# A change to a kernel

A Trainium2 kernel in raw Bass. Each change is traced through the code before it is run; then its result is given, and at the end why.

## The inputs

From the reference program:

~~~python
kernel_name = 'mk_seq_preln_d4_jaxref_r8_61da82'
~~~

The reference program's inputs, by name, type and shape:

~~~text
L0_attn_x: float32 [4, 512, 128]
L0_attn_Wq: float32 [128, 128]
L0_attn_Wk: float32 [128, 128]
L0_attn_Wv: float32 [256, 128]
L0_attn_Wg: float32 [256, 128]
L0_attn_Wgk1: float32 [32, 128]
L0_attn_Wgk2: float32 [128, 32]
L0_attn_bgk2: float32 [128]
L0_attn_Wout: float32 [128, 256]
L0_attn_rms_w: float32 [64]
L0_ffn_w_gate: float32 [16, 128]
L0_ffn_w1_e: float32 [16, 64, 128]
L0_ffn_w3_e: float32 [16, 64, 128]
L0_ffn_w2_e: float32 [16, 128, 64]
L0_ffn_w1_s: float32 [128, 128]
L0_ffn_w3_s: float32 [128, 128]
L0_ffn_w2_s: float32 [128, 128]
L1_attn_q_a: float32 [16, 128, 64]
L1_attn_q_b: float32 [16, 64, 8]
L1_attn_k_a: float32 [16, 128, 64]
L1_attn_k_b: float32 [16, 64, 8]
L1_attn_v_w: float32 [128, 128]
L1_attn_v_b: float32 [128]
L1_attn_o_w: float32 [128, 128]
L1_attn_o_b: float32 [128]
L1_ffn_up: float32 [8, 256, 128]
L1_ffn_gate: float32 [8, 256, 128]
L1_ffn_down: float32 [8, 128, 256]
L1_ffn_router: float32 [8, 128]
L1_ffn_w_up_s: float32 [256, 128]
L1_ffn_w_gate_s: float32 [256, 128]
L1_ffn_w_down_s: float32 [128, 256]
L2_attn_ln1_g: float32 [128]
L2_attn_ln1_b: float32 [128]
L2_attn_ln2_g: float32 [128]
L2_attn_ln2_b: float32 [128]
L2_attn_ca_sub_w: float32 [2, 384, 128]
L2_attn_ca_Wl_w: float32 [1, 2]
L2_attn_ca_W_w: float32 [384, 128]
L2_attn_ca_B_w: float32 [384, 128]
L2_attn_ca_sub_b: float32 [2, 384]
L2_attn_ca_Wl_b: float32 [1, 2]
L2_attn_ca_W_b: float32 [384]
L2_attn_ca_B_b: float32 [384]
L2_attn_cp_sub_w: float32 [2, 128, 128]
L2_attn_cp_Wl_w: float32 [1, 2]
L2_attn_cp_W_w: float32 [128, 128]
L2_attn_cp_B_w: float32 [128, 128]
L2_attn_cp_sub_b: float32 [2, 128]
L2_attn_cp_Wl_b: float32 [1, 2]
L2_attn_cp_W_b: float32 [128]
L2_attn_cp_B_b: float32 [128]
L2_attn_cf_sub_w: float32 [2, 512, 128]
L2_attn_cf_Wl_w: float32 [1, 2]
L2_attn_cf_W_w: float32 [512, 128]
L2_attn_cf_B_w: float32 [512, 128]
L2_attn_cf_sub_b: float32 [2, 512]
L2_attn_cf_Wl_b: float32 [1, 2]
L2_attn_cf_W_b: float32 [512]
L2_attn_cf_B_b: float32 [512]
L2_attn_cm_sub_w: float32 [2, 128, 512]
L2_attn_cm_Wl_w: float32 [1, 2]
L2_attn_cm_W_w: float32 [128, 512]
L2_attn_cm_B_w: float32 [128, 512]
L2_attn_cm_sub_b: float32 [2, 128]
L2_attn_cm_Wl_b: float32 [1, 2]
L2_attn_cm_W_b: float32 [128]
L2_attn_cm_B_b: float32 [128]
L2_ffn_w1_w: float32 [512, 128]
L2_ffn_w1_s: float32 [512]
L2_ffn_w2_w: float32 [512, 128]
L2_ffn_w2_s: float32 [512]
L2_ffn_h1_w: float32 [512, 512]
L2_ffn_h1_s: float32 [512]
L2_ffn_h2_w: float32 [512, 512]
L2_ffn_h2_s: float32 [512]
L2_ffn_w3_w: float32 [128, 512]
L2_ffn_w3_s: float32 [128]
L3_attn_Wq: float32 [1024, 128]
L3_attn_bq: float32 [1024]
L3_attn_Wk: float32 [1024, 128]
L3_attn_bk: float32 [1024]
L3_attn_Wv: float32 [1024, 128]
L3_attn_bv: float32 [1024]
L3_attn_Wo: float32 [128, 1024]
L3_attn_bo: float32 [128]
L3_ffn_wg: float32 [128, 8]
L3_ffn_w1: float32 [8, 128, 512]
L3_ffn_b1: float32 [8, 512]
L3_ffn_w2: float32 [8, 512, 128]
L3_ffn_b2: float32 [8, 128]
~~~

## The kernel

This version passes the check below. Parts that the changes do not touch are left out, as marked.

~~~python
from contextlib import ExitStack
import concourse.bass as bass
from concourse import mybir
import numpy as np
STAGES = (0, 1, 2, 3, 4, 5, 6, 7)
ALU = mybir.AluOpType
ACT = mybir.ActivationFunctionType
AX = mybir.AxisListType
F32 = mybir.dt.float32
F32R = mybir.dt.float32r
BF16 = mybir.dt.bfloat16
U32 = mybir.dt.uint32
P = 128
B, S, D = 4, 512, 128
TPC = S // P
# ... lines 16 to 32 left out
    def wait(self, n=None):
# ... lines 34 to 39 left out
class Shared:
    def __init__(self, nc, ctx, weights, extra):
# ... lines 42 to 47 left out
        self.sems, self.old_sems, self.fresh, self.stale = ExitStack(), ExitStack(), [], []
# ... lines 49 to 60 left out
    def stage_over(self):
        self.old_sems.close()
        self.old_sems, self.sems = self.sems, ExitStack()
# ... lines 64 to 71 left out
    def spare(self, ctx, name, stage, n):
# ... lines 73 to 78 left out
        return ctx.enter_context(self.nc.sbuf_tensor(name, [P, n], F32))[:, :]
# ... lines 80 to 97 left out
    def __init__(self, sh, ctx, tag, ps=None, src=None, keep=None, affine=None, split=False):
# ... lines 99 to 103 left out
        self.sh, self.ps, self.keep, self.affine = sh, ps, keep, affine
# ... lines 105 to 203 left out
class SplitWeights:
    def __init__(self, sh, ctx, tag, pieces):
        self.nc, self.tag, self.pieces, self.parts = sh.nc, tag, pieces, []
        for n, piece in enumerate(pieces):
            self.parts.append([ctx.enter_context(sh.nc.sbuf_tensor(f"{tag}_w{n}_{m}", [P, piece.shape[1]], F32R))
                               for m in ("hi", "lo")])
        self.s_hi, self.s_lo = sh.sem(f"{tag}_w_hi_ready"), sh.sem(f"{tag}_w_lo_ready")
    def scalar(self, which=None):
        for n in which or range(len(self.pieces)):
            self.nc.scalar.copy(self.parts[n][0][:, :], self.pieces[n]).then_inc(self.s_hi, 1)
# ... lines 214 to 218 left out
def ranks(nc, st, rank, s, before, gt, eq, parts=(0, 1, 2)):
# ... lines 220 to 242 left out
def gated_linear_attention(sh, stage, heads=4, dk=32, dv=64, rank=32, gate_norm=32.0, rms_eps=1e-5):
# ... lines 244 to 249 left out
    with ExitStack() as ctx:
        sb = lambda m, shape, dt=F32: ctx.enter_context(nc.sbuf_tensor(f"{tag}_{m}", shape, dt))
        sem = lambda m: sh.sem(f"{tag}_{m}")
        bank = lambda m, n=1: ctx.enter_context(nc.psum_tensor(f"{tag}_{m}", [P, n, S], F32))
# ... lines 254 to 275 left out
        turn = sb("wait_carrier", [P, 1])
# ... lines 277 to 290 left out
        s_y, s_x = sem("y_ready"), sem("x_updated")
# ... lines 292 to 322 left out
        part = lambda k: slice(k * TPC * heads // 2, (k + 1) * TPC * heads // 2)
# ... lines 324 to 335 left out
        block = ctx.enter_context(nc.Block())
        @block.sync
        def _(sp):
            sh.load_next(sp, stage)
            for c in range(B):
                if c < 2:
                    sp.wait_ge(s_cleared, c + 1)
                sp.wait_ge(s_qk, 2 * c + 1)
                for h in range(heads):
                    rows = slice(h * dk, (h + 1) * dk)
                    sp.dma_start(qx[rows, c % 2, h, :], qT[rows, c % 2, :]).then_inc(s_qx[c % 2], 16)
# ... lines 347 to 407 left out
        def _(pe):
# ... lines 409 to 524 left out
            def project_out(c):
# ... lines 526 to 532 left out
                last.then_inc(s_y, 1)
# ... lines 534 to 539 left out
            def project_half(k):
# ... lines 541 to 547 left out
                last.then_inc(s_y, 1)
# ... lines 549 to 581 left out
        def _(act):
# ... lines 583 to 651 left out
            def turned_o(c):
                act.wait_ge(s_ogT, c + 1)
                if c:
                    act.wait_ge(s_y, c)
                for k in range(2):
                    nc.scalar.copy(ogT[:, k, :], ps_o[:, k, :]).then_inc(s_ogTs, 1)
            def turned_half(k):
                act.wait_ge(s_ogT, B + k)
                if k == 0:
                    act.wait_ge(s_y, B - 1)
# ... lines 662 to 704 left out
        def _(dve):
# ... lines 706 to 722 left out
            def gate_input(c):
                dve.wait_ge(s_zp, c + 1)
                nc.vector.tensor_tensor(by_chunk(z[:, :]), by_chunk(odd_bank("z", c)),
                                        w["bgk2"].unsqueeze(1).broadcast_to([P, TPC, P]), ADD).then_inc(s_z, 1)
# ... lines 727 to 827 left out
            def gated(c):
# ... lines 829 to 831 left out
                nc.vector.tensor_tensor(by_head(og[:, :, :]),
                                        ps_o[:, :, :].rearrange("p k (i h e) -> p (k i h) e", h=heads, e=dv),
                                        rrms[:, :].unsqueeze(2).broadcast_to([P, TPC * heads, dv]), MUL).then_inc(s_on, 1)
# ... lines 835 to 837 left out
            def residual(c):
                dve.wait_ge(s_y, c + 1)
                nc.vector.tensor_tensor(sh.x[:, tiles(c), :], sh.x[:, tiles(c), :],
                                        odd_bank("y", c).rearrange("p (t d) -> p t d", t=TPC), ADD).then_inc(s_x, 1)
# ... lines 842 to 859 left out
            def residual_half(k):
                dve.wait_ge(s_y, B + k)
                ts = slice((B - 1) * TPC + k * TPC // 2, (B - 1) * TPC + (k + 1) * TPC // 2)
                nc.vector.tensor_tensor(sh.x[:, ts, :], sh.x[:, ts, :],
                                        odd_bank("y", B - 1, k).rearrange("p (t d) -> p t d", t=TPC)[:, two(k), :],
                                        ADD).then_inc(s_x, 1)
# ... lines 866 to 920 left out
def route_groups(nc, st, part, s, comb, before, gt, eq, small, groups=4, top_groups=2, top=4):
# ... lines 922 to 947 left out
    if part in (2, 3, 4):
# ... lines 949 to 958 left out
def routed_ffn(sh, stage, n_exp, f_exp, f_shared, score_func, route, part_steps):
# ... lines 960 to 965 left out
    K, LAG, DEEP = 3 * n_exp, 3, 4
    with ExitStack() as ctx:
        sb = lambda n, shape, dt=F32: ctx.enter_context(nc.sbuf_tensor(f"{tag}_{n}", shape, dt))
        sem = lambda n: sh.sem(f"{tag}_{n}")
        bank = lambda n, shape=(P, S), dt=F32: ctx.enter_context(nc.psum_tensor(f"{tag}_{n}", list(shape), dt))
# ... lines 971 to 974 left out
        ps_route = bank("route")
# ... lines 976 to 983 left out
        hidden = sb("hidden", [P, DEEP, S])
# ... lines 985 to 988 left out
        parts = parts_wide[:, :, 0:K].rearrange("p t (a e) -> p t a e", a=3)
# ... lines 990 to 995 left out
        before = sb("before", [P, n_exp, n_exp], BF16)
# ... lines 997 to 1003 left out
        s_gated, s_hidden = sem("gated_done"), sem("hidden_ready")
        s_hi, s_lo = sem("hidden_hi_ready"), sem("hidden_lo_ready")
        s_down, s_yT, s_turned, s_x = sem("down_done"), sem("yT_copied"), sem("y_turned"), sem("x_updated")
        block = ctx.enter_context(nc.Block())
# ... lines 1008 to 1013 left out
        def _(sp):
            sh.load_next(sp, stage)
        @block.gpsimd
        def _(pool):
            nc.gpsimd.memset(pick[:, :], 0.0).then_inc(s_pick, 1)
            for part in range(3):
                pool.wait_ge(s_pick, part + 1)
                nc.gpsimd.affine_select(out=pick[:, :], in_=pick[:, :], compare_op=ALU.not_equal, fill=1.0,
                                        base=-part * n_exp, pattern=[[-1, n_exp]],
                                        channel_multiplier=1).then_inc(s_pick, 1)
            make_before(nc, pool, before, n_exp, s_before)
            ln.rstd_of(pool, 0)
            split.gpsimd(pool, range(2))
            ln.rstd_of(pool, 1)
            ln.rstd_of(pool, 2)
            split.gpsimd(pool, range(2, 3))
            ln.rstd_of(pool, 3)
            split.gpsimd(pool, range(3, 6))
            for n in range(total):
                if n % UPP == 0 and n < units - 2 * UPP:
                    block_no = n // UPP + 2
                    split.gpsimd(pool, range(3 * block_no, 3 * block_no + 3))
                pool.wait_ge(s_hi, n + 1)
                nc.gpsimd.tensor_tensor(hid_lo[:, n % DEEP, :], hidden[:, n % DEEP, :],
                                        hid_hi[:, n % DEEP, :].bitcast(F32), ALU.subtract).then_inc(s_lo, 1)
        @block.tensor
        def _(pe):
# ... lines 1041 to 1048 left out
            def gate_up(n):
                c, u = divmod(n, units)
                if n >= 2:
                    pe.wait_ge(s_hidden, n - 1)
# ... lines 1053 to 1072 left out
            def turn_parts(c):
# ... lines 1074 to 1076 left out
                if c >= 2:
                    pe.wait_ge(s_x, c - 1)
# ... lines 1079 to 1081 left out
            def down(n):
                c, u = divmod(n, units)
                pe.wait_ge(s_lo, n + 1)
                if n == 0:
                    pe.wait_ge(ln.ready, B)
                if u == 0 and c >= 1:
                    pe.wait_ge(s_yT, c)
                us = slice(u % UPP * P, (u % UPP + 1) * P)
                if c == 0 and u % UPP == 0:
                    pe.wait_ge(split.s_lo, u // UPP * 3 + 3)
                w_hi, w_lo = split.parts[u // UPP * 3 + 2]
                nc.tensor.matmul(ps_yT[:, :], w_hi[:, us], hid_hi[:, n % DEEP, :], start=(u == 0), stop=False)
                nc.tensor.matmul(ps_yT[:, :], w_lo[:, us], hid_hi[:, n % DEEP, :], start=False, stop=False)
                nc.tensor.matmul(ps_yT[:, :], w_hi[:, us], hid_lo[:, n % DEEP, :], start=False,
                                 stop=(u == units - 1)).then_inc(s_down, 1)
# ... lines 1097 to 1122 left out
        def _(act):
# ... lines 1124 to 1134 left out
            def high(n):
                act.wait_ge(s_hidden, n + 1)
                if n >= DEEP:
                    act.wait_ge(s_down, n - DEEP + 1)
                nc.scalar.copy(hid_hi[:, n % DEEP, :], hidden[:, n % DEEP, :]).then_inc(s_hi, 1)
            def take_y(c):
                act.wait_ge(s_down, (c + 1) * units)
# ... lines 1142 to 1161 left out
        def _(dve):
# ... lines 1163 to 1171 left out
            def update(c):
                dve.wait_ge(s_turned, c + 1)
                nc.vector.tensor_tensor(sh.x[:, tiles(c), :], sh.x[:, tiles(c), :],
                                        ps_route[:, :].rearrange("p (t d) -> p t d", t=TPC), ALU.add).then_inc(s_x, 1)
# ... lines 1176 to 1181 left out
            nc.vector.tensor_copy(sel[:, :, :].rearrange("p u f -> p (u f)").rearrange("p (e f) -> p e f", e=n_exp),
                                  pick[:, :].unsqueeze(2).broadcast_to([P, n_exp, f_exp])).then_inc(s_sel, 1)
# ... lines 1184 to 1192 left out
            for n in range(total):
# ... lines 1194 to 1197 left out
                if u < n_shared:
                    nc.vector.tensor_tensor(hidden[:, n % DEEP, :], silu[:, n % 2, :], ps_up[n % 2][:, :],
                                            ALU.mult).then_inc(s_hidden, 1)
                else:
# ... lines 1202 to 1204 left out
                    nc.vector.tensor_tensor(hidden[:, n % DEEP, :], gated[:, n % 2, :], ps_comb[n % 2][:, :],
                                            ALU.mult).then_inc(s_hidden, 1)
# ... lines 1207 to 1216 left out
def ternary_ffn(sh, stage, hid=512):
    nc, w, tag = sh.nc, sh.w(stage), f"s{stage}"
    n = hid // P
    with ExitStack() as ctx:
        sb = lambda m, shape, dt=F32: ctx.enter_context(nc.sbuf_tensor(f"{tag}_{m}", shape, dt))
        sem = lambda m: sh.sem(f"{tag}_{m}")
        bank = lambda m, shape=(P, S): ctx.enter_context(nc.psum_tensor(f"{tag}_{m}", list(shape), F32))
        ps_a = [bank(f"a{i}") for i in range(2)]
        ps_b = [bank(f"b{i}") for i in range(2)]
        ps_y = [bank(f"y{i}", (P, TPC, D)) for i in range(2)]
        ps_t = [bank(f"t{i}") for i in range(2)]
# ... lines 1228 to 1240 left out
        s_y, s_x = sem("y_summed"), sem("x_updated")
# ... lines 1242 to 1246 left out
        block = ctx.enter_context(nc.Block())
        @block.sync
        def _(sp):
            sh.load_next(sp, stage)
            if clear:
                sp.wait_ge(s_empty, 3)
                sp.dma_start(sh.disp[0:SLOTS7].rearrange("(p r) d -> p r d", p=P), empty[:, :, :]).then_inc(
                    sh.slots_cleared, 16)
                sp.dma_start(sh.outs[0:2 * T].rearrange("(p r) d -> p r d", p=P), empty[:, :, 0:D]).then_inc(
                    sh.slots_cleared, 16)
                sp.wait_ge(sh.slots_cleared, 32)
        @block.gpsimd
        def _(pool):
            ln.rstd_of(pool, 0)
            split.gpsimd(pool, range(2 + n))
            for c in range(B):
                if c == 2 and clear:
                    nc.gpsimd.iota(empty_i[:, :], pattern=[[1, SLOTS7 // P]], base=T,
                                   channel_multiplier=SLOTS7 // P).then_inc(s_empty, 1)
                    nc.gpsimd.memset(empty[:, :, 0:D], 0.0).then_inc(s_empty, 1)
                    pool.wait_ge(s_empty, 2)
                    nc.gpsimd.tensor_copy(empty[:, :, D], empty_i[:, :]).then_inc(s_empty, 1)
                if c + 1 < B:
                    ln.rstd_of(pool, c + 1)
                for i, h in enumerate((h0, h1)):
                    if c == 0 and i == 1:
                        split.gpsimd(pool, range(2 + n, 2 + 2 * n))
                    for k in range(n):
                        pool.wait_ge(s_hi[i], c * n + k + 1)
                        nc.gpsimd.tensor_tensor(lo[i][:, k, :], h[:, k, :], hi[i][:, k, :].bitcast(F32),
                                                ALU.subtract).then_inc(s_lo[i], 1)
        @block.tensor
        def _(pe):
            pe.sem_inc(s_p1, 1)
            pe.sem_inc(s_y, 1)
# ... lines 1282 to 1284 left out
            for c in range(B):
# ... lines 1286 to 1321 left out
                pe.wait_ge(s_x, 1 + c)
# ... lines 1323 to 1328 left out
                last.then_inc(s_y, 1)
        @block.scalar
        def _(act):
            act.wait_ge(sh.wsem[stage], 16)
            split.scalar(range(2))
            ln.copied(act, 0)
            split.scalar(range(2, 2 + n))
            for c in range(B):
                for f in range(n):
                    act.wait_ge(s_up, c * n + f + 1)
                    nc.scalar.activation(silu[:, f % 2, :], ps_a[f % 2][:, :], ACT.Silu,
                                         scale=w["w1_s"][:, f:f + 1]).then_inc(s_silu, 1)
                if c + 1 < B:
                    ln.copied(act, c + 1)
                if c == 0:
                    split.scalar(range(2 + n, 2 + 2 * n))
                for s_sum, first, ps, out, scale, s_out in ((s_p1, 1, ps_a, h1, w["h1_s"], s_h1),
                                                            (s_p2, 0, ps_b, h2, w["h2_s"], s_h2)):
                    for f in range(n):
                        act.wait_ge(s_sum, first + c * n + f + 1)
                        if s_out is s_h2 and f == 0:
                            act.wait_ge(s_y, 1 + c)
                        nc.scalar.activation(out[:, f, :], ps[f % 2][:, :], ACT.Gelu,
                                             scale=scale[:, f:f + 1]).then_inc(s_out, 1)
        @block.vector
        def _(dve):
            dve.sem_inc(s_h0, 1)
            dve.sem_inc(s_x, 1)
# ... lines 1357 to 1366 left out
            for c in range(B):
# ... lines 1368 to 1385 left out
                dve.wait_ge(s_y, 1 + c + 1)
                nc.vector.tensor_tensor(sh.x[:, tiles(c), :], sh.x[:, tiles(c), :], ps_y[0][:, :, :],
                                        ALU.add).then_inc(s_x, 1)
QUADS = H8 // 4
# ... lines 1390 to 1420 left out
        for name, lag, part in TEMPLATE:
# ... lines 1422 to 1431 left out
def causal_attention(sh, stage, ctx, ln, probs, p1, p2, po, pm, wst, qk_bias, s_wst, wv, wo, v_bias, o_bias, scale,
# ... lines 1433 to 1458 left out
    s_oT, s_oTs, s_y, s_x = sem("o_transposed"), sem("oT_in_sbuf"), sem("y_ready"), sem("x_updated")
# ... lines 1460 to 1463 left out
    block = ctx.enter_context(nc.Block())
# ... lines 1465 to 1470 left out
    def _(sp):
        if extra:
            sp.dma_start(extra[0], extra[1]).then_inc(extra[2], 16)
        sh.load_next(sp, stage)
    @block.gpsimd
    def _(pool):
# ... lines 1477 to 1490 left out
        for c in range(B):
            ts = slice(c * TPC, (c + 1) * TPC)
            nc.gpsimd.tensor_tensor(resid[:, ts, :], resid[:, ts, :],
                                    o_bias.unsqueeze(1).broadcast_to([P, TPC, D]), ALU.add).then_inc(s_bias, 1)
# ... lines 1495 to 1511 left out
        if hs is not None:
            for c in range(B):
                ts = slice(c * TPC, (c + 1) * TPC)
                pool.wait_ge(s_x, c + 1)
                nc.gpsimd.tensor_tensor(sh.x[:, ts, :], sh.x[:, ts, :], hs[:, ts, :], ALU.add)
    @block.tensor
    def _(pe):
# ... lines 1519 to 1587 left out
        def turn(q):
            pe.wait_ge(s_oq, q + 1)
            for i in range(TPC):
                last = nc.tensor.transpose(po[:, i * P:(i + 1) * P], oq[:, i * P:(i + 1) * P], sh.ident[:, :])
            last.then_inc(s_turn, 1)
# ... lines 1593 to 1598 left out
        def project_out(item):
# ... lines 1600 to 1602 left out
            last.then_inc(s_y, 1)
# ... lines 1604 to 1624 left out
    def _(act):
        before_scalar(act)
        act.wait_ge(s_setup, SETUP)
        for item in plan:
            if item[0] in ("q", "k"):
                q, k = item[1], "qk".index(item[0])
                g = q % QUADS
                act.wait_ge(s_proj, 2 * q + k + 1)
                if q:
                    act.wait_ge(s_stack, 2 * (q - 1) + k + 1)
                nc.scalar.activation(low[:, k, :], pm[:, :], ACT.Identity, bias=low_bias[:, k, g:g + 1],
                                     scale=sel[:, k:k + 1]).then_inc(s_low, 1)
            elif item[0] == "exp_done":
                _, q, r = item
                n = EXPS * q + r
                act.wait_ge(s_sc, n + 1)
                if r == 0 and q >= 2:
                    act.wait_ge(s_pv, q - 1)
                if r < 4:
                    nc.scalar.activation(probs[:, q % 2, r, :], p2[n % 2][:, :], ACT.Exp, scale=scale).then_inc(s_exp, 1)
                else:
                    half = slice((r - 4) * S, (r - 3) * S)
                    nc.scalar.activation(probs[:, q % 2, 4, half].rearrange("p (b n) -> p b n", b=2),
                                         p2[n % 2][:, :].rearrange("p (b n) -> p b n", b=2)[:, :, 0:2 * P],
                                         ACT.Exp, scale=scale).then_inc(s_exp, 1)
            elif item[0] == "pv_done":
                act.wait_ge(s_pv, item[1] + 1)
                nc.scalar.copy(oq[:, :], po[:, :]).then_inc(s_oq, 1)
            elif item[0] == "oT_done":
                act.wait_ge(s_oT, item[1] + 1)
                nc.scalar.copy(oT, pm[:, :]).then_inc(s_oTs, 1)
    @block.vector
    def _(dve):
# ... lines 1658 to 1670 left out
        else:
            st.did(nc.vector.tensor_copy(bias[:, 0, :], qk_bias[:, 0:QUADS]))
            st.then(nc.vector.tensor_tensor(bias[:, 1, :], qk_bias[:, QUADS:2 * QUADS],
                                            one[:, :].broadcast_to([P, QUADS]), ALU.add))
# ... lines 1675 to 1681 left out
        for item in plan:
# ... lines 1683 to 1689 left out
            elif item[0] == "v_done":
# ... lines 1691 to 1694 left out
                nc.vector.tensor_tensor(v32[:, c % 2, :, :, 0:HD8],
                                        pm[:, :].rearrange("p (i h d) -> p i h d", i=TPC, h=H8),
                                        v_bias.rearrange("p (h d) -> p h d", h=H8).unsqueeze(1).broadcast_to(
# ... lines 1698 to 1716 left out
            elif item[0] == "norm":
# ... lines 1718 to 1725 left out
                nc.vector.tensor_tensor(
                    o[:, :, 32 * g:32 * g + 32].rearrange("p t (x d) -> p t x d", x=4), quad[:, :, :, 0:HD8],
                    recip[:, :, :].unsqueeze(3).broadcast_to([P, TPC, 4, HD8]), ALU.mult).then_inc(s_norm, 1)
            elif item[0] == "y_done":
                d = item[1]
                dve.wait_ge(s_y, d + 1)
                dve.wait_ge(s_bias, d + 1)
                ts = slice(d * TPC, (d + 1) * TPC)
                nc.vector.tensor_tensor(resid[:, ts, :], resid[:, ts, :],
                                        pm[:, :].rearrange("p (t d) -> p t d", t=TPC), ALU.add).then_inc(s_x, 1)
def low_rank_attention(sh, stage):
    nc, w, tag = sh.nc, sh.w(stage), f"s{stage}"
    R = 64
    with ExitStack() as ctx:
        bank = lambda m, shape=(P, S): ctx.enter_context(nc.psum_tensor(f"{tag}_{m}", list(shape), F32))
# ... lines 1741 to 1748 left out
        def factors_tensor(pe):
            for k in range(2):
                rows = slice(k * R, (k + 1) * R)
# ... lines 1752 to 1757 left out
        def factors_scalar(act):
            act.wait_ge(s_zero, 2)
            for k in range(2):
                act.wait_ge(s_prod, k + 1)
                nc.scalar.copy(wst[0][:, k, :, 0:3, :], p2[k][:, 0:D].rearrange("p (h d) -> p h d", h=H8).unsqueeze(
                    2).broadcast_to([P, H8, 3, HD8])).then_inc(s_whi, 1)
            ln.scalar(act)
        def weights_vector(dve):
            ln.vector(dve)
            dve.wait_ge(sh.wsem[stage], 16)
            for k in range(2):
                dve.wait_ge(s_whi, k + 1)
                nc.vector.tensor_tensor(wst[1][:, k, :, 0:3, :],
                                        p2[k][:, 0:D].rearrange("p (h d) -> p h d", h=H8).unsqueeze(2).broadcast_to(
# ... lines 1772 to 1785 left out
def generated_attention(sh, stage):
    nc, w, tag = sh.nc, sh.w(stage), f"s{stage}"
    width = sum(n for _, n in L2_SEGMENTS)
    with ExitStack() as ctx:
        bank = lambda m, shape=(P, S): ctx.enter_context(nc.psum_tensor(f"{tag}_{m}", list(shape), F32))
# ... lines 1791 to 1806 left out
        def three_times(k):
            return gen["ca_w"][:, k * D:(k + 1) * D].rearrange("p (h d) -> p h d", h=H8).unsqueeze(
                2).broadcast_to([P, H8, 3, HD8])
# ... lines 1810 to 1822 left out
        def tanh_scalar(act):
# ... lines 1824 to 1826 left out
            for k, (name, m) in enumerate(L2_SEGMENTS):
                for i, sub in enumerate((w["sub0"], sub1)):
# ... lines 1829 to 1856 left out
def generated_mlp(sh, stage, hid=512):
# ... lines 1858 to 1860 left out
    with ExitStack() as ctx:
        sb = lambda m, shape, dt=F32: ctx.enter_context(nc.sbuf_tensor(f"{tag}_{m}", shape, dt))
        sem = lambda m: sh.sem(f"{tag}_{m}")
        bank = lambda m, shape=(P, S): ctx.enter_context(nc.psum_tensor(f"{tag}_{m}", list(shape), F32))
        ps_h = [bank(f"h{i}") for i in range(4)]
        ps_y = [bank(f"y{i}", (P, TPC, D)) for i in range(2)]
        ps_t = [bank(f"t{i}") for i in range(2)]
        ln = LayerNorm(sh, ctx, tag, ps_t, src=sh.hs, affine=(w["ln2_g"], w["ln2_b"]))
        h = sb("h", [P, 4, S])
        s_h, s_gelu, s_y, s_x, s_bias = (sem("h_summed"), sem("h_ready"), sem("y_summed"), sem("x_updated"),
                                         sem("bias_added"))
        block = ctx.enter_context(nc.Block())
        @block.gpsimd
        def _(pool):
            for c in range(B):
                ln.rstd_of(pool, c)
            for c in range(B):
                pool.wait_ge(ln.s_xn, (c + 1) * TPC)
                ts = slice(c * TPC, (c + 1) * TPC)
                nc.gpsimd.tensor_tensor(sh.x[:, ts, :], sh.x[:, ts, :],
                                        gen["cm_b"].unsqueeze(1).broadcast_to([P, TPC, D]), ALU.add).then_inc(s_bias, 1)
        @block.tensor
        def _(pe):
            pe.sem_inc(s_y, 1)
            ln.turned(pe, 0)
            for c in range(B):
                pe.wait_ge(ln.ready, c + 1)
                for f in range(n):
                    pe.wait_ge(s_gelu, 1 + c * n + f)
                    nc.tensor.matmul(ps_h[f][:, :], gen["cf_w"][:, f * P:(f + 1) * P], sh.xnT[:, cols(c)],
                                     start=True, stop=True).then_inc(s_h, 1)
                if c + 1 < B:
                    ln.turned(pe, c + 1)
                pe.wait_ge(s_x, 1 + c)
                for k in range(n):
                    pe.wait_ge(s_gelu, 4 + c * n + k + 1)
                    for i in range(TPC):
                        last = nc.tensor.matmul(ps_y[0][:, i, :], h[:, k, i * P:(i + 1) * P],
                                                gen["cm_w"][:, k * D:(k + 1) * D], start=(k == 0 and i == 0),
                                                stop=(k == n - 1), skip_group_check=True)
                last.then_inc(s_y, 1)
        @block.scalar
        def _(act):
            act.sem_inc(s_gelu, 4)
            ln.copied(act, 0)
            for c in range(B):
                for f in range(n):
                    act.wait_ge(s_h, c * n + f + 1)
                    if f == 0:
                        act.wait_ge(s_y, 1 + c)
                    nc.scalar.activation(h[:, f, :], ps_h[f][:, :], ACT.Gelu_apprx_tanh,
                                         bias=gen["cf_b"][:, f:f + 1]).then_inc(s_gelu, 1)
                    if f == 1 and c + 1 < B:
                        ln.copied(act, c + 1)
        @block.vector
        def _(dve):
            dve.sem_inc(s_x, 1)
            ln.stats_of(dve, 0)
            for c in range(B):
                if c + 1 < B:
                    ln.stats_of(dve, c + 1)
                ln.scaled(dve, c)
            for c in range(B):
                dve.wait_ge(s_bias, c + 1)
                dve.wait_ge(s_y, 1 + c + 1)
                nc.vector.tensor_tensor(sh.x[:, tiles(c), :], sh.x[:, tiles(c), :], ps_y[0][:, :, :],
                                        ALU.add).then_inc(s_x, 1)
# ... lines 1928 to 1930 left out
        sh.hs = ctx.enter_context(nc.sbuf_tensor("hs", [P, NT, D], F32))
# ... lines 1932 to 1957 left out
def full_attention(sh, stage, heads=16, dh=64):
# ... lines 1959 to 1962 left out
    with ExitStack() as ctx:
        sb = lambda m, shape, dt=F32: ctx.enter_context(nc.sbuf_tensor(f"{tag}_{m}", shape, dt))
        sem = lambda m: sh.sem(f"{tag}_{m}")
        bank = lambda m, n=1: ctx.enter_context(nc.psum_tensor(f"{tag}_{m}", [P, n, S], F32))
        pj = [bank(f"odd_jobs{i}")[:, 0, :] for i in range(2)]
        p1, p2 = bank("for_max", 2), bank("scores", 2)
        both = bank("pv_and_sums", 2)
# ... lines 1970 to 1996 left out
        s_y, s_x, s_bias = sem("y_summed"), sem("x_updated"), sem("o_bias_added")
# ... lines 1998 to 2000 left out
        fills = {item: k for k, item in enumerate(odd)}
        chunks = [(m, half) for half in range(2) for m in WEIGHTS]
        split_at = {chunk: k + 1 for k, chunk in enumerate(chunks)}
        block = ctx.enter_context(nc.Block())
        def emptied(item):
# ... lines 2006 to 2014 left out
            return s_x, TPC * item[1] + item[2] + 1
        def max_bank(g, j):
            return both if g == 0 and j % 2 else p1
        def split_product(out, stationary, moving):
            for part, (a, b) in enumerate(((0, 0), (1, 0), (0, 1))):
# ... lines 2020 to 2022 left out
        def _(sp):
            sh.load_next(sp, stage)
        @block.gpsimd
        def _(pool):
            def add_bias(c):
                pool.wait_ge(ln.s_xn, (c + 1) * TPC)
                pool.wait_ge(s_bo, 1)
                ts = slice(c * TPC, (c + 1) * TPC)
                nc.gpsimd.tensor_tensor(sh.x[:, ts, :], sh.x[:, ts, :],
                                        bo[:, :].unsqueeze(1).broadcast_to([P, TPC, D]), ALU.add).then_inc(s_bias, 1)
            def low_weights(k):
                m, half = chunks[k]
                at = slice(half * S, (half + 1) * S)
# ... lines 2036 to 2065 left out
        def _(pe):
            pe.wait_ge(sh.wsem[stage], 16)
            for k in range(PAIRS):
                last = nc.tensor.matmul(po[:, 0:D], w["bv"][:, k:k + 1].broadcast_to([P, P]),
# ... lines 2070 to 2076 left out
            for item in plan:
# ... lines 2078 to 2080 left out
                elif what == "proj":
# ... lines 2082 to 2084 left out
                    m, at = WEIGHTS[k], slice(n * P, (n + 1) * P)
# ... lines 2086 to 2089 left out
                elif what == "v":
# ... lines 2091 to 2095 left out
                    rows, at = slice(i * P, (i + 1) * P), slice(half * S, (half + 1) * S)
                    split_product(ps, (x_hi[:, c % 2, rows], x_lo[:, c % 2, rows]),
                                  (w_hi["wv"][:, at], w_lo["wv"][:, at])).then_inc(s_v, 1)
                elif what == "max":
# ... lines 2100 to 2106 left out
                    for x in range(2):
                        rows = slice(x * dh, (x + 1) * dh)
# ... lines 2109 to 2117 left out
                elif what == "sc":
                    _, g, j = item
                    at, slot = slice(j * P, (j + 1) * P), g % SLOTS
# ... lines 2121 to 2126 left out
                    for part in range(4):
                        for x in range(2):
                            rows = slice(x * dh, (x + 1) * dh)
# ... lines 2130 to 2162 left out
                elif what == "out":
# ... lines 2164 to 2169 left out
                    last.then_inc(s_y, 1)
        @block.scalar
        def _(act):
            act.wait_ge(sh.wsem[stage], 16)
            for m, half in chunks:
                at = slice(half * S, (half + 1) * S)
# ... lines 2176 to 2212 left out
        def _(dve):
            for item in plan:
# ... lines 2215 to 2222 left out
                elif what == "scaled":
# ... lines 2224 to 2227 left out
                    if item[1] == 0:
# ... lines 2229 to 2231 left out
                        nc.vector.tensor_copy(pick[:, :], any_of[:, :].broadcast_to([P, P])).then_inc(s_const, 1)
# ... lines 2233 to 2252 left out
                elif what == "recip":
                    _, g, j = item
                    at = slice(j * P, (j + 1) * P)
# ... lines 2256 to 2259 left out
                elif what == "norm":
# ... lines 2261 to 2264 left out
                    if c and n == 0:
                        dve.wait_ge(s_y, TPC * c)
                    nc.vector.tensor_tensor(oT[:, n, :], po, recip[:, :], ALU.mult).then_inc(s_norm, 1)
                elif what == "out":
                    _, c, i = item
                    t = c * TPC + i
                    dve.wait_ge(s_y, t + 1)
                    dve.wait_ge(s_bias, c + 1)
                    nc.vector.tensor_tensor(sh.x[:, t, :], sh.x[:, t, :], pj[fills[item] % 2][:, 0:D],
                                            ALU.add).then_inc(s_x, 1)
def dispatched_ffn(sh, stage, n_exp=8, hid=512, top=2):
    nc, w, tag = sh.nc, sh.w(stage), f"s{stage}"
    cap = top * (-(-T // n_exp))
    slots = n_exp * cap
    U = top * NT
    n_up, n_slot = hid // P, cap // P
    assert cap == S
    GROUP, K16 = 4, top * n_exp
    with ExitStack() as ctx:
        sb = lambda m, shape, dt=F32: ctx.enter_context(nc.sbuf_tensor(f"{tag}_{m}", shape, dt))
        sem = lambda m: sh.sem(f"{tag}_{m}")
        bank = lambda m: ctx.enter_context(nc.psum_tensor(f"{tag}_{m}", [P, S], F32))
        ps_t = [bank(f"turned{i}") for i in range(2)]
# ... lines 2288 to 2293 stand in the diff
        xn = sb("xn", [P, NT, ROW])
        ln = LayerNorm(sh, ctx, tag, ps_t, keep=xn[:, :, 0:D])
        token_i = sb("token_int", [P, NT], mybir.dt.int32)
        slot_i = sb("slot_int", [P, n_slot], mybir.dt.int32)
        slot = sb("slot", [P, n_slot])
        slot_first = sb("first_slots", [P, n_exp])
        second = sb("second_choice", [P, n_exp, n_slot])
        place = sb("place", [P, 2, n_slot])
        place_i = sb("place_int", [P, 2, n_slot], U32)
        tri = sb("tri", [P, P], BF16)
        ones = sb("ones", [P, P], BF16)
        before = sb("before", [P, n_exp, n_exp])
# ... lines 2306 to 2313 left out
        chosen = sb("chosen", [P, NT, top, n_exp], BF16)
        slot_of = sb("slot_in_expert", [P, NT, top, n_exp])
        run = sb("counts_so_far", [P, top, n_exp])
        limit = sb("slot_limit", [P, n_exp])
        kept, picked = sb("kept", [P, NT, n_exp]), sb("picked", [P, NT, n_exp])
        weighted = sb("weighted", [P, NT, top, n_exp])
# ... lines 2320 to 2324 left out
        rows = sb("rows", [P, 3, n_slot, ROW])
        rowsT = sb("rowsT", [P, 2, S])
        hidden = sb("hidden", [P, 2, n_up, S])
        y = sb("y", [P, 2, n_slot, D])
        back = sb("back", [P, U, D])
        w1, w2 = sb("w1", [P, n_exp * hid]), sb("w2", [P, n_exp * hid])
        b2 = sb("b2", [P, n_exp * D])
# ... lines 2332 to 2339 left out
        s_up, s_hidden, s_down, s_y = sem("up_done"), sem("hidden_ready"), sem("down_done"), sem("y_ready")
        s_out, s_x = [sem(f"y_stored{i}") for i in range(2)], sem("x_steps")
        s_back = [sem(f"rows_back{i}") for i in range(U // GROUP)]
        groups = [k * B + c for c in range(B) for k in range(top)]
        block = ctx.enter_context(nc.Block())
        @block.sync
        def _(sp):
            sh.load_next(sp, stage)
            n = n_exp * hid
            sp.dma_start(w1[:, :], sh.extra[stage][:, 0:n]).then_inc(s_w1, 16)
            sp.dma_start(w2[:, :], sh.extra[stage][:, n:2 * n]).then_inc(s_w2, 16)
            sp.dma_start(b2[:, :], sh.extra[stage][:, 2 * n:]).then_inc(s_w2, 16)
            sp.wait_ge(s_put, 16 * U)
            for e in range(n_exp):
                if e >= 3:
                    sp.wait_ge(s_turn, e - 2)
                    sp.wait_ge(s_placed, e - 2)
                sp.dma_start(rows[:, e % 3, :, :], disp[e * cap:(e + 1) * cap].rearrange(
                    "(t p) d -> p t d", p=P)).then_inc(s_rows[e % 3], 16)
            for half in s_out:
                sp.wait_ge(half, 16 * n_slot * n_exp // 2)
            for g in groups:
# ... lines 2362 to 2367 stand in the diff
            nc.gpsimd.memset(ones[:, :], 1.0).then_inc(s_const, 1)
            nc.gpsimd.memset(tri[:, :], 1.0).then_inc(s_const, 1)
            nc.gpsimd.memset(run[:, 1, :], 0.0).then_inc(s_const, 1)
            nc.gpsimd.iota(spare_i[:, :], pattern=[[P, U]], base=slots, channel_multiplier=1).then_inc(s_const, 1)
            nc.gpsimd.iota(token_i[:, :], pattern=[[P, NT]], base=0, channel_multiplier=1).then_inc(s_number, 1)
            nc.gpsimd.iota(slot_i[:, :], pattern=[[P, n_slot]], base=0, channel_multiplier=1).then_inc(s_number, 1)
            ln.rstd_of(pool, 1)
            make_before(nc, pool, before, n_exp, s_before)
            pool.wait_ge(s_const, 4)
# ... lines 2377 to 2381 left out
                nc.gpsimd.indirect_dma_start(disp, bass.IndirectOffsetOnAxis(ap=idx[:, u:u + 1], axis=0),
                                             xn[:, u % NT, :], None).then_inc(s_put, 16)
            pool.wait_ge(sh.slots_cleared, 32)
            for c in range(B):
                pool.wait_ge(s_idx, c + 1)
                for t in range(c * TPC, (c + 1) * TPC):
                    put(t)
            pool.wait_ge(s_second, 1)
            for t in range(NT):
# ... lines 2391 to 2398 stand in the diff
        def _(pe):
            pe.wait_ge(sh.wsem[stage], 16)
            def route(c):
                logits = ps_route[c % 2][:, 0:TPC * n_exp].rearrange("p (t e) -> p t e", t=TPC)
                pe.wait_ge(ln.ready, c + 1)
                if c >= 2:
                    pe.wait_ge(s_less, c - 1)
                for i, t in enumerate(range(c * TPC, (c + 1) * TPC)):
                    last = nc.tensor.matmul(logits[:, i, :], sh.xnT[:, t * P:(t + 1) * P], w["wg"],
                                            start=True, stop=True)
                last.then_inc(s_logits, 1)
            def count(c):
# ... lines 2411 to 2415 left out
                ps, n = ps_count[c % 2], TPC * K16
# ... lines 2417 to 2432 left out
            def turn(e):
                pe.wait_ge(s_rows[e % 3], 16 * (e // 3 + 1))
                if e >= 2:
                    pe.wait_ge(s_rowsT, e - 1)
                for i in range(n_slot):
                    last = nc.tensor.transpose(ps_t[e % 2][:, i * P:(i + 1) * P], rows[:, e % 3, i, 0:D], sh.ident[:, :])
                last.then_inc(s_turn, 1)
            def up(e):
                pe.wait_ge(s_rowsT, e + 1)
                for f in range(n_up):
                    m = e * n_up + f
                    if m >= 2:
# ... lines 2445 to 2450 stand in the diff
                    pe.wait_ge(s_y, e - 1)
                for i in range(n_slot):
                    for f in range(n_up):
                        m = e * n_up + f
                        last = nc.tensor.matmul(ps_y[e % 2][:, i * P:(i + 1) * P], hidden[:, e % 2, f, i * P:(i + 1) * P],
                                                w2[:, m * D:(m + 1) * D], start=(f == 0 and i == 0),
                                                stop=(f == n_up - 1), skip_group_check=True)
                last.then_inc(s_down, 1)
# ... lines 2459 to 2471 stand in the diff
            for c in range(B):
                ln.copied(act, c)
                act.wait_ge(s_less, c + 1)
                mine = probs[:, c * TPC:(c + 1) * TPC, :]
                nc.scalar.activation(mine, mine, ACT.Exp).then_inc(s_exp, 1)
            for e in range(n_exp):
                act.wait_ge(s_turn, e + 1)
                if e >= 2:
                    act.wait_ge(s_up, (e - 1) * n_up)
                nc.scalar.copy(rowsT[:, e % 2, :], ps_t[e % 2][:, :]).then_inc(s_rowsT, 1)
                for f in range(n_up):
                    m = e * n_up + f
                    act.wait_ge(s_up, m + 1)
                    if e >= 2 and f == 0:
                        act.wait_ge(s_down, e - 1)
                    nc.scalar.activation(hidden[:, e % 2, f, :], ps_up[m % 2][:, :], ACT.Relu,
                                         bias=w["b1"][:, m:m + 1]).then_inc(s_hidden, 1)
        @block.vector
        def _(dve):
            st = Steps(dve, s_route, 0, ROUTE_DISPATCH_STEPS)
            wide = lambda a: a.unsqueeze(2).broadcast_to([P, a.shape[1], n_exp])
            every = lambda a, n: a.unsqueeze(1).broadcast_to([P, n] + list(a.shape[1:]))
            def less_max(c):
                dve.wait_ge(s_logits, c + 1)
                ts = slice(c * TPC, (c + 1) * TPC)
                logits = ps_route[c % 2][:, 0:TPC * n_exp].rearrange("p (t e) -> p t e", t=TPC)
                st.then(nc.vector.tensor_reduce(stat[:, ts], logits, AX.X, ALU.max))
                nc.vector.tensor_tensor(probs[:, ts, :], logits, wide(stat[:, ts]), ALU.subtract).then_inc(s_less, 1)
            def choose(c):
                ts = slice(c * TPC, (c + 1) * TPC)
# ... lines 2502 to 2509 left out
                for k in range(top):
# ... lines 2511 to 2513 left out
            def keep(ts, k):
                n = ts.stop - ts.start
                us = slice(k * NT + ts.start, k * NT + ts.stop)
# ... lines 2517 to 2525 left out
            def give_slots(c):
                ts = slice(c * TPC, (c + 1) * TPC)
                dve.wait_ge(s_count, c + 1)
                within = ps_count[c % 2][:, 0:TPC * K16].rearrange("p (t k e) -> p t k e", t=TPC, k=top)
                st.then(nc.vector.tensor_tensor(slot_of[:, ts, :, :], within, every(run[:, :, :], TPC), ALU.add))
                st.did(nc.vector.tensor_tensor(run[:, :, :], run[:, :, :], ps_count[c % 2][:, TPC * K16:(TPC + 1) * K16].rearrange(
                    "p (k e) -> p k e", k=top), ALU.add))
# ... lines 2533 to 2562 left out
            keep(slice(0, NT), 1).then_inc(s_second, 1)
            dve.wait_ge(s_second, 1)
            by_choice = lambda a: a.rearrange("p (k t) -> p t k", k=top)
            st.then(nc.vector.tensor_tensor(weighted[:, :, :, :], chosen[:, :, :, :],
                                            probs[:, :, :].unsqueeze(2).broadcast_to([P, NT, top, n_exp]), ALU.mult))
# ... lines 2568 to 2570 left out
            for k in range(top):
# ... lines 2572 to 2577 left out
            at = Steps(dve, s_place, 0, 2 + n_exp)
            n_first = slot_first[:, :].unsqueeze(2).broadcast_to([P, n_exp, n_slot])
            at.then(nc.vector.tensor_tensor(second[:, :, :], slot[:, :].unsqueeze(1).broadcast_to([P, n_exp, n_slot]),
                                            n_first, ALU.is_ge))
            at.then(nc.vector.tensor_scalar(second[:, :, :], second[:, :, :], float(T), None, ALU.mult))
            dve.wait_ge(s_w2, 32)
            for e in range(n_exp):
                dve.wait_ge(s_rows[e % 3], 16 * (e // 3 + 1))
                if e >= 2:
# ... lines 2587 to 2592 stand in the diff
                                        ALU.add).then_inc(s_y, 1)
            at.end()
            for n, u in enumerate(g * GROUP + i for g in groups for i in range(GROUP)):
                if u % GROUP == 0:
                    dve.wait_ge(s_back[u // GROUP], 16)
                if u >= NT:
                    dve.wait_ge(s_x, n - GROUP + 1)
                nc.vector.scalar_tensor_tensor(out=sh.x[:, u % NT, :], in0=back[:, u, :], scalar=gate[:, u:u + 1],
                                               in1=sh.x[:, u % NT, :], op0=ALU.mult, op1=ALU.add).then_inc(s_x, 1)
ROUTE_DISPATCH_STEPS = 96
def program(nc, x_in, weights, extra, out):
    with ExitStack() as ctx:
        sh = Shared(nc, ctx, weights, extra)
        sem = lambda n: ctx.enter_context(nc.semaphore(n))
        s_x, s_zero, s_id, s_half, s_out = (sem("x_loaded"), sem("ident_cleared"), sem("ident_made"),
                                            sem("mhalf_made"), sem("x_stored"))
        with nc.Block() as block:
            @block.sync
            def _(sp):
                for c in range(B):
                    sp.dma_start(sh.x[:, c * TPC:(c + 1) * TPC, :],
                                 x_in[c].rearrange("(t p) d -> p t d", p=P)).then_inc(s_x, 16)
                sh.load_weights(sp, list(weights)[0])
                sp.wait_ge(s_x, 16 * B)
            @block.gpsimd
            def _(pool):
                nc.gpsimd.memset(sh.mhalf[:, :], -0.5).then_inc(s_half, 1)
                for n, m in enumerate((sh.ident, sh.identb)):
                    nc.gpsimd.memset(m[:, :], 0.0).then_inc(s_zero, 1)
# ... lines 2622 to 2638 stand in the diff
    3: lambda sh, s: routed_ffn(sh, s, 8, 256, 256, ACT.Copy, route_top1, ROUTE_TOP1_STEPS),
    2: low_rank_attention,
    4: generated_block,
    5: ternary_ffn,
    6: full_attention,
    7: dispatched_ffn,
}
def _t(a):
    import numpy as np
# ... lines 2648 to 2653 left out
def _stacked(v):
    import numpy as np
    parts = np.zeros((2, QUADS, 4, 4, HD8), v.dtype)
    parts[:, :, :, 0:3, :] = v.reshape(2, QUADS, 4, 1, HD8)
    return parts.reshape(2 * QUADS, P).T
def _rows(v):
    import numpy as np
    return np.broadcast_to(v.reshape(1, -1), (P, v.size))
def _layout(stage, a):
    import numpy as np
    cat = lambda *parts: np.concatenate(parts, axis=1)
# ... lines 2665 to 2668 left out
    if stage == 1:
        down = cat(_fold(_t(a["w2_s"])), _fold(a["w2_e"].transpose(0, 2, 1).reshape(-1, D)))
        return [("router", _t(a["w_gate"])), ("gate", cat(_t(a["w1_s"]), _t(a["w1_e"]))),
                ("up", cat(_t(a["w3_s"]), _t(a["w3_e"]))), ("down", down)]
# ... lines 2673 to 2677 left out
    if stage == 3:
        down = cat(_fold(_t(a["w_down_s"])), _fold(a["down"].transpose(0, 2, 1).reshape(-1, D)))
        return [("router", _t(a["router"])), ("gate", cat(_t(a["w_gate_s"]), _t(a["gate"]))),
                ("up", cat(_t(a["w_up_s"]), _t(a["up"]))), ("down", down)]
# ... lines 2682 to 2701 left out
    if stage == 7:
        down = a["w2"].reshape(8, 4, P, D).transpose(2, 0, 1, 3).reshape(P, -1)
        return [("wg", a["wg"]), ("b1", a["b1"].reshape(-1, P).T),
                ("extra", cat(a["w1"].transpose(1, 0, 2).reshape(D, -1), down, _rows(a["b2"])))]
    if stage == 5:
        return [("w1", _t(a["w1_w"])), ("w2", _t(a["w2_w"])), ("h1", _fold(_t(a["h1_w"]))),
# ... lines 2708 to 2711 left out
def kernel(**inputs):
# ... lines 2713 to 2719 left out
    for stage in STAGES:
        mine = {k[len(_NAMES[stage]) + 1:]: np.asarray(v) for k, v in inputs.items()
                if k.startswith(_NAMES[stage] + "_")}
        parts = _layout(stage, mine)
        if parts[-1][0] == "extra":
            late = np.ascontiguousarray(parts.pop()[1])
            arrays[f"extra{stage}"] = late
            extra[stage] = nc.dram_tensor(f"extra{stage}", list(late.shape), F32, kind="ExternalInput").ap()
        packed = np.zeros((P, sum(v.shape[1] for _, v in parts)), np.float32)
        at, table = 0, []
        for name, v in parts:
# ... lines 2731 to 2738 left out
~~~

## The check

Each version is built for the chip and then run in the instruction-level simulator with its race detector on. The run must end, and the outputs must be finite and agree with the reference within bounds. A version can fail by a data race, a semaphore race, a deadlock, NaN or inf, wrong values, a read of memory that it has not written, or a refusal by the build. The simulator fills memory that was never written with NaN and refuses most reads of bytes that still belong to an earlier tile.

## Change 1, to the kernel above

~~~diff
--- before.py
+++ after.py
@@ -2288,6 +2288,7 @@
         ps_up = [bank(f"up{i}") for i in range(2)]
         ps_y = [bank(f"y{i}") for i in range(2)]
         ps_route, ps_count = [bank("route"), ps_up[0]], [bank("count"), ps_up[1]]
+        last_banks = [ps_route[0], ps_count[0], ps_t[0], ps_y[1]]
         ROW = D + 1
         disp, outs = sh.disp, sh.outs
         assert slots == SLOTS7
@@ -2362,6 +2363,11 @@
                 at = g * GROUP
                 sp.dma_start(back[:, at:at + GROUP, :], outs[at * P:(at + GROUP) * P].rearrange(
                     "(t p) d -> p t d", p=P)).then_inc(s_back[g], 16)
+            for c in range(B):
+                sp.wait_ge(s_x, top * TPC * (c + 1))
+                sp.dma_start(sh.out[c].rearrange("(t p) d -> p t d", p=P),
+                             sh.x[:, c * TPC:(c + 1) * TPC, :]).then_inc(sh.s_out, 16)
+            sp.wait_ge(sh.s_out, 16 * B)
         @block.gpsimd
         def _(pool):
             ln.rstd_of(pool, 0)
@@ -2391,8 +2397,8 @@
                 put(NT + t)
             for e in range(n_exp):
                 pool.wait_ge(s_placed, e + 1)
-                pool.wait_ge(s_y, e + 1)
                 for i in range(n_slot):
+                    pool.wait_ge(s_y, e + 1 + (i if e == n_exp - 1 else 0))
                     nc.gpsimd.indirect_dma_start(outs, bass.IndirectOffsetOnAxis(ap=place_i[:, e % 2, i:i + 1], axis=0),
                                                  y[:, e % 2, i, :], None).then_inc(s_out[e % 2], 16)
         @block.tensor
@@ -2445,6 +2451,16 @@
                         pe.wait_ge(s_hidden, m - 1)
                     nc.tensor.matmul(ps_up[m % 2][:, :], w1[:, m * P:(m + 1) * P], rowsT[:, e % 2, :],
                                      start=True, stop=True).then_inc(s_up, 1)
+            def down_last():
+                e = n_exp - 1
+                pe.wait_ge(s_hidden, n_exp * n_up)
+                pe.wait_ge(s_y, e - 1)
+                for i in range(n_slot):
+                    for f in range(n_up):
+                        m = e * n_up + f
+                        last = nc.tensor.matmul(last_banks[i][:, 0:P], hidden[:, e % 2, f, i * P:(i + 1) * P],
+                                                w2[:, m * D:(m + 1) * D], start=(f == 0), stop=(f == n_up - 1))
+                    last.then_inc(s_down, 1)
             def down(e):
                 pe.wait_ge(s_hidden, (e + 1) * n_up)
                 if e >= 2:
@@ -2459,13 +2475,14 @@
             turn(0)
             pe.wait_ge(s_w1, 16)
             pe.wait_ge(s_w2, 32)
-            for e in range(n_exp):
+            for e in range(n_exp - 1):
                 up(e)
-                if e + 1 < n_exp:
-                    turn(e + 1)
+                turn(e + 1)
                 if e >= 1:
                     down(e - 1)
-            down(n_exp - 1)
+            down(n_exp - 2)
+            up(n_exp - 1)
+            down_last()
         @block.scalar
         def _(act):
             act.wait_ge(sh.wsem[stage], 16)
@@ -2587,6 +2604,12 @@
                     dve.wait_ge(s_out[e % 2], 16 * n_slot * (e // 2))
                 at.then(nc.vector.tensor_tensor(place[:, e % 2, :], rows[:, e % 3, :, D], second[:, e, :], ALU.add))
                 nc.vector.tensor_copy(place_i[:, e % 2, :], place[:, e % 2, :]).then_inc(s_placed, 1)
+                if e == n_exp - 1:
+                    for i in range(n_slot):
+                        dve.wait_ge(s_down, e + 1 + i)
+                        nc.vector.tensor_tensor(y[:, e % 2, i, :], last_banks[i][:, 0:P], b2[:, e * D:(e + 1) * D],
+                                                ALU.add).then_inc(s_y, 1)
+                    continue
                 dve.wait_ge(s_down, e + 1)
                 nc.vector.tensor_tensor(y[:, e % 2, :, :], ps_y[e % 2][:, :].rearrange("p (t d) -> p t d", t=n_slot),
                                         b2[:, e * D:(e + 1) * D].unsqueeze(1).broadcast_to([P, n_slot, D]),
@@ -2622,17 +2645,10 @@
                     pool.wait_ge(s_zero, n + 1)
                     nc.gpsimd.affine_select(out=m[:, :], in_=m[:, :], compare_op=ALU.not_equal, fill=1.0,
                                             base=0, pattern=[[-1, P]], channel_multiplier=1).then_inc(s_id, 1)
+        sh.out, sh.s_out = out, s_out
         for stage in weights:
             RUN[stage](sh, stage)
             sh.stage_over()
-        with nc.Block() as block:
-            @block.sync
-            def _(sp):
-                for c in range(B):
-                    sp.dma_start(out[c].rearrange("(t p) d -> p t d", p=P),
-                                 sh.x[:, c * TPC:(c + 1) * TPC, :]).then_inc(s_out, 16)
-                sp.wait_ge(s_out, 16 * B)
-        sh.old_sems.close()
 RUN = {
     0: gated_linear_attention,
     1: lambda sh, s: routed_ffn(sh, s, 16, 64, 128, ACT.Sigmoid, route_groups, ROUTE_GROUPS_STEPS),
~~~

### Trace

1. The diff in order:
- `last_banks` aliases four existing PSUM banks: route, count, `ps_t[0]`, `ps_y[1]`.
- SP in stage 7 gains four output DMAs from `sh.x`, waits on `s_x`, and a final wait on `sh.s_out`.
- Pool: the `s_y` wait moves inside the `i` loop, with an offset for e = 7.
- PE gains `down_last`, writing `last_banks[i][:, 0:P]` with four `s_down` increments.
- PE order becomes down(6), up(7), `down_last`.
- DVE for e = 7 does four adds into `y[:, 1, i, :]` with four `s_y` increments, then `continue`.
- `program` sets `sh.out` and `sh.s_out`, and drops the output block and the final `sh.old_sems.close()`.

2. Shapes of the new operands. `bank(m)` in this stage is `[P, S]` F32, one 2 KiB bank. The matmul writes 128 columns of it. The DVE add takes PSUM [P,128], `b2[:, e*D:(e+1)*D]` [P,128] and writes `y[:, 1, i, :]` [P,128]. Only one input is in PSUM, and all are fp32. This is legal.

3. Accumulation bits. Each of the four banks receives one group, f = 0..3, with `start=(f == 0)`. The Trainium skill's PSUM page says `first_mm` clears the bits of the whole bank for the written quadrants, and the next matmuls then add. Could a second start destroy an open group? Group i lives alone in its own bank, so starting group i+1 clears a different bank. The stale bits left by down(5) in `ps_y[1]` are cleared at i = 3, f = 0. The sums are right.

4. Who last used each bank before `down_last`?
- `ps_y[1]`: down(5) wrote it, and DVE's e = 5 add is `s_y` increment 6. `pe.wait_ge(s_y, e - 1)` is 6. Ordered.
- `ps_t[0]`: turn(6) wrote it, and ACT's copy is `s_rowsT` increment 7. up(7) waits for `s_rowsT` 8 earlier on PE. Ordered.
- route bank: the last reader is `less_max(2)`, whose subtract gives `s_less` 3. ACT waits for `s_less` up to 4 before its expert loop, and PE waits for `s_hidden` 32 from ACT. Ordered.
- count bank: the last reader is `give_slots(2)`. Those DVE operations are in `st` steps, and later `st.then` steps and `s_second` come before the expert loop. PE's wait for `s_y` 6 therefore follows them.

5. Bank collisions in the tail. While DVE reads `last_banks[0]` after `s_down` 8, PE writes count, then `ps_t[0]`, then `ps_y[1]`. While DVE reads `ps_y[0]` for e = 6, PE may be in up(7) on `ps_up` or writing route. ACT reads `ps_up[m % 2]` or `ps_t[1]`. None of these pairs share a bank. PE never returns to a bank of the tail.

6. Counts on `s_down`. down(0..6) give 1..7, and `down_last` gives 8, 9, 10, 11. DVE waits `e + 1` = 1..7, then `e + 1 + i` = 8..11. ACT waits at most `e - 1` = 6. Each value names exactly one producer, and all are on PE in order.

7. Counts on `s_y`. DVE gives 1..7 for e = 0..6, then 8..11. Pool at e = 0 waits for 1 four times; at e = 6 for 7; at e = 7 for 8, 9, 10, 11. Could i = 3 leave before its row is written? Its wait is 11, the fourth add. PE's highest wait is 6. Closed.

8. Reordered PE stream. The loop e = 0..6 does up(e), turn(e+1), down(e-1), so it ends with up(6), turn(7), down(5). down(6) then waits for `s_hidden` 28. ACT at e = 6 needs `s_turn` 7, `s_up` 20 and up to 28, and `s_down` 5; all are already issued. down(6) also needs `s_y` 5, from the e = 4 add. up(7) needs `s_rowsT` 8: ACT needs `s_turn` 8 and `s_up` 24. Its first m = 28 waits for `s_hidden` 27. ACT for e = 7, f = 0 waits for `s_down` 6, given by down(5). `down_last` waits for `s_hidden` 32. No cycle appears.

9. SBUF reuse behind that order. `hidden[:, 1]` for e = 7 is overwritten after `s_down` 6, when down(5) has read it. down(6) reads `hidden[:, 0]`, which nothing rewrites. `y[:, 1]` for e = 7 follows `dve.wait_ge(s_out[e % 2], 16 * n_slot * (e // 2))`, 16*4*3 = 192, exactly the twelve DMAs of e = 1, 3, 5. The new DVE adds write `y[:, 1, 1..3, :]` while Pool's DMA reads row 0, which is disjoint.

10. Skipped lines after `continue`. Only the old wait, add and `s_y` increment are skipped. `at.then` is still called 2 + 8 times, matching `Steps(dve, s_place, 0, 2 + n_exp)`. Pool still issues 4 scatters per expert, so each `s_out[half]` reaches 256, which SP awaits.

11. Output DMAs. `groups` is 0, 4, 1, 5, 2, 6, 3, 7. The final DVE loop handles u = 0..3 then 16..19, so tiles 0..3 finish at `s_x` 8; tiles 4..7 at 16; tiles 12..15 at 32. SP waits 8, 16, 24, 32. Could `s_x` carry earlier increments? DVE's wait at n = 4 is for 1 and must mean the first addition to tile 0, which fits a zero base. DVE goes on writing tiles 4..7 while SP reads tiles 0..3, disjoint. SP has already issued all `back` loads before its first `s_x` wait, so the wait cannot block them.

12. `sh.s_out` against the local name. `s_out` inside the stage is a list, whereas SP increments `sh.s_out`, set before the stage loop. It receives 4*16 = 64 and the only wait is 64. The Trainium skill's DMA page warns that an intermediate count on a shared semaphore does not identify which transfer landed; only the full total is awaited here, so the warning does not bite.

13. Removed block and close. The removed block held only the DMAs and their wait, both now in stage 7, the last entry of `STAGES`. `s_x` now orders DVE before SP. Dropping `sh.old_sems.close()` leaves stage 7's semaphores unreleased at the end of `program`, with no later allocation. The inner part of `stage_over` is left out, but it still runs after every stage. No printed line needs the last release; a small builder doubt remains.

14. Forecast: the version should pass. The riskiest new access is PE's write into `ps_t[0]` and `ps_y[1]`, closed by up(7)'s `pe.wait_ge(s_rowsT, e + 1)` and by `pe.wait_ge(s_y, e - 1)`. The early output read is closed by `sp.wait_ge(s_x, top * TPC * (c + 1))`.

Verdict before the run: it passes the check (chance of passing: 88 in 100).

### Result

The version passed the check. It also gave the right result on a Trainium2 chip.

## Why change 1 passed

A near version failed with a data race:

~~~text
PsumBankConflict: PSUM bank conflict (core 0): DVE READ(s7_y1) and the earlier PE WRITE(s7_y1) both use PSUM bank 5, partitions 0-31, and nothing orders them: the earlier instruction is PE instruction #7142 and engine DVE is only synchronized with PE instructions through #7132.
Prior Instruction I-19544 :  PE Matmult out=[dt.float32@s7_y1_set+384:[[512, 128], [1, 128]]] in=[dt.float32@s7_w2_set+3712:[[4096, 128], [1, 128]], dt.float32@s7_hidden_set+2944:[[4096, 128], [1, 128]]] start_tensor_calc=False stop_tensor_calc=False tile_size=(128, 128) tile_position=(0, 0) 
[cut]
~~~

From that version to this one:

~~~diff
--- before.py
+++ after.py
@@ -2289,4 +2289,5 @@
         ps_y = [bank(f"y{i}") for i in range(2)]
         ps_route, ps_count = [bank("route"), ps_up[0]], [bank("count"), ps_up[1]]
+        last_banks = [ps_route[0], ps_count[0], ps_t[0], ps_y[1]]
         ROW = D + 1
         disp, outs = sh.disp, sh.outs
@@ -2451,4 +2452,14 @@
                     nc.tensor.matmul(ps_up[m % 2][:, :], w1[:, m * P:(m + 1) * P], rowsT[:, e % 2, :],
                                      start=True, stop=True).then_inc(s_up, 1)
+            def down_last():
+                e = n_exp - 1
+                pe.wait_ge(s_hidden, n_exp * n_up)
+                pe.wait_ge(s_y, e - 1)
+                for i in range(n_slot):
+                    for f in range(n_up):
+                        m = e * n_up + f
+                        last = nc.tensor.matmul(last_banks[i][:, 0:P], hidden[:, e % 2, f, i * P:(i + 1) * P],
+                                                w2[:, m * D:(m + 1) * D], start=(f == 0), stop=(f == n_up - 1))
+                    last.then_inc(s_down, 1)
             def down(e):
                 pe.wait_ge(s_hidden, (e + 1) * n_up)
@@ -2461,6 +2472,5 @@
                                                 w2[:, m * D:(m + 1) * D], start=(f == 0 and i == 0),
                                                 stop=(f == n_up - 1), skip_group_check=True)
-                    if e == n_exp - 1 or i == n_slot - 1:
-                        last.then_inc(s_down, 1)
+                last.then_inc(s_down, 1)
             turn(0)
             pe.wait_ge(s_w1, 16)
@@ -2473,5 +2483,5 @@
             down(n_exp - 2)
             up(n_exp - 1)
-            down(n_exp - 1)
+            down_last()
         @block.scalar
         def _(act):
@@ -2595,11 +2605,14 @@
                 at.then(nc.vector.tensor_tensor(place[:, e % 2, :], rows[:, e % 3, :, D], second[:, e, :], ALU.add))
                 nc.vector.tensor_copy(place_i[:, e % 2, :], place[:, e % 2, :]).then_inc(s_placed, 1)
-                parts = [slice(i, i + 1) for i in range(n_slot)] if e == n_exp - 1 else [slice(0, n_slot)]
-                for i, part in enumerate(parts):
-                    dve.wait_ge(s_down, e + 1 + i)
-                    nc.vector.tensor_tensor(y[:, e % 2, part, :],
-                                            ps_y[e % 2][:, :].rearrange("p (t d) -> p t d", t=n_slot)[:, part, :],
-                                            b2[:, e * D:(e + 1) * D].unsqueeze(1).broadcast_to(
-                                                [P, part.stop - part.start, D]), ALU.add).then_inc(s_y, 1)
+                if e == n_exp - 1:
+                    for i in range(n_slot):
+                        dve.wait_ge(s_down, e + 1 + i)
+                        nc.vector.tensor_tensor(y[:, e % 2, i, :], last_banks[i][:, 0:P], b2[:, e * D:(e + 1) * D],
+                                                ALU.add).then_inc(s_y, 1)
+                    continue
+                dve.wait_ge(s_down, e + 1)
+                nc.vector.tensor_tensor(y[:, e % 2, :, :], ps_y[e % 2][:, :].rearrange("p (t d) -> p t d", t=n_slot),
+                                        b2[:, e * D:(e + 1) * D].unsqueeze(1).broadcast_to([P, n_slot, D]),
+                                        ALU.add).then_inc(s_y, 1)
             at.end()
             for n, u in enumerate(g * GROUP + i for g in groups for i in range(GROUP)):
~~~

The easy place to break is the last expert's tail. DVE now starts on piece 0 at `dve.wait_ge(s_down, e + 1 + i)`, value 8, while PE is still computing pieces 1 to 3. The PSUM page's rule, which the message enforces, is that PE and DVE may not use one bank and quadrant at once, even at disjoint columns.

`last_banks = [ps_route[0], ps_count[0], ps_t[0], ps_y[1]]` keeps this right: each piece has its own bank, and PE never returns to a bank once it has released it with `last.then_inc(s_down, 1)`.

The near version released pieces equally early but kept all four in `ps_y[e % 2]`. The named PE write is at `s7_y1_set+384`, with `w2` offset 3712 = 29 * 128 and `hidden` offset 2944 = 2048 + 512 + 384. That is e = 7, f = 1, i = 3. DVE was synchronized only through #7132. If each matmul takes one number, #7142 is the second matmul of piece 3 and #7132 ends piece 0, so the DVE read is likely that of piece 0.

The borrowed banks are free: the route and count readers come before the expert loop, `s_rowsT` 8 covers `ps_t[0]`, and `s_y` 6 covers the e = 5 read of `ps_y[1]`.

The trace in hindsight. Step 5 decided it: it pairs DVE's read after `s_down` 8 with PE's writes to count, `ps_t[0]` and `ps_y[1]`, and finds no shared bank. Step 4 supplies the earlier users of those banks. Recounted: `s_down` and `s_y` both end at 11, the `s_out` wait at e = 7 is 192, SP's `s_x` waits are 8, 16, 24 and 32, and `sh.s_out` reaches 64.

The rest of `stage_over` is left out. The run settles its doubt about the dropped `sh.old_sems.close()`: the build accepted it. Step 4's count bank leans on partly unprinted DVE lines. The chip's right result is separate evidence from the simulator's pass.

To carry over. When a PSUM result is handed to a reader piece by piece while PE computes the rest, check that the pieces lie in different banks or quadrants, not merely different columns, and that every earlier reader of each borrowed bank is ordered before PE's first write.
